# A change to a kernel

A Trainium2 kernel in raw Bass. Each change is traced through the code before it is run; then its result is given, and at the end why.

## The inputs

The reference program's inputs, by name, type and shape:

~~~text
x: float32 [16, 128, 256]
ctx_2048: float32 [16, 128, 256]
L0_xattn_Wh: float32 [2, 128, 128]
L0_xattn_wg_w: float32 [256, 256]
L0_xattn_wo_w: float32 [256, 256]
L0_xattn_gn_gamma: float32 [256]
L0_xattn_gn_beta: float32 [256]
L0_ffn_gate_w: float32 [8, 256]
L0_ffn_w_gate: float32 [8, 256, 176]
L0_ffn_w_up: float32 [8, 256, 176]
L0_ffn_w_down: float32 [8, 176, 256]
L0_ffn_shgate_w: float32 [256]
L0_ffn_shw_gate: float32 [256, 352]
L0_ffn_shw_up: float32 [256, 352]
L0_ffn_shw_down: float32 [352, 256]
L1_xattn_theta_w: float32 [64, 128]
L1_xattn_theta_b: float32 [64]
L1_xattn_phi_w: float32 [64, 128]
L1_xattn_phi_b: float32 [64]
L1_xattn_g_w: float32 [64, 128]
L1_xattn_g_b: float32 [64]
L1_xattn_ln_gamma: float32 [64, 256]
L1_xattn_ln_beta: float32 [64, 256]
L1_xattn_out_w: float32 [128, 64]
L1_xattn_out_b: float32 [128]
L1_ffn_w_gate: float32 [1024, 256]
L1_ffn_w_up: float32 [1024, 256]
L1_ffn_w_down: float32 [256, 1024]
~~~

## The kernel

This version passes the check below. Parts that the changes do not touch are left out, as marked.

~~~python
from contextlib import ExitStack
import concourse.bass as bass
from concourse import mybir
ALU = mybir.AluOpType
ACT = mybir.ActivationFunctionType
AX = mybir.AxisListType
F32 = mybir.dt.float32
F32R = mybir.dt.float32r
BF16 = mybir.dt.bfloat16
P = 128
NB = 16
D = 256
DC = D // P
HEADS, HD = 2, 128
NE, HE, HS = 8, 176, 352
HID = NE * HE + HS
NCH = -(-HID // P)
CH = [min(P, HID - P * j) for j in range(NCH)]
NROUTE = NE + 1
GT = 4
NG = NB // GT
GN = GT * P
# ... lines 23 to 52 left out
    def sb(self, name, shape, dt=F32, stack=None):
        return (stack or self.stack).enter_context(self.nc.sbuf_tensor(name, shape, dt))
# ... lines 55 to 64 left out
    def __init__(self, core, name, rows=P):
# ... lines 66 to 76 left out
def norm_stats(dve, n, src, t, u, base=0):
    dve.bn_stats(n.stats[:, u], src).then_inc(n.stats_done[u], 1)
def stats_landed(dve, n, t, u, base=0):
    if not isinstance(t, int):
        dve.wait_ge(n.stats_done[u], t + base + 1)
def norm_aggr(dve, n, t, u, eps, base=0):
    if isinstance(t, int):
        dve.wait_ge(n.stats_done[u], t + base + 1)
    dve.bn_aggr(n.mv[:, u], n.stats[:, u]).then_inc(n.mv_done[u], 1)
    dve.wait_ge(n.mv_done[u], t + base + 1)
    dve.wait_ge(n.rstd_done[u], t + base)
    dve.tensor_scalar(n.ve[:, u:u + 1], n.mv[:, u, 1:2], eps, None, ALU.add).then_inc(n.ve_done[u], 1)
def norm_rstd(pool, n, half, t, u, base=0):
    pool.wait_ge(n.ve_done[u], t + base + 1)
    pool.tensor_tensor(n.rstd[:, u:u + 1], n.ve[:, u:u + 1], half[:, u:u + 1], ALU.pow).then_inc(n.rstd_done[u], 1)
def normalise(dve, n, out, src, t, u, base=0):
    dve.wait_ge(n.rstd_done[u], t + base + 1)
    dve.tensor_scalar(out, src, n.mv[:, u, 0:1], n.rstd[:, u:u + 1], ALU.subtract, ALU.mult).then_inc(n.h_done[u], 1)
def program(nc, a, out, upto="all"):
    with ExitStack() as stack:
        whole = Core(nc, stack)
        bank = [stack.enter_context(nc.psum_tensor(f"bank{i}", [P, 512], F32)) for i in range(8)]
        x = whole.sb("x", [P, NB, D])
        ident = whole.sb("ident", [P, P])
        identb = whole.sb("identb", [P, P], BF16)
        half = whole.sb("half", [P, 2])
        kept = whole.sb("kept", [P, NB, D])
        late_w = whole.sb("late_w", [P, 3, IC * D])
        wabs_part = whole.sb("wabs_part", [P, NG, 3])
        late_in = whole.sem("late_in")
        late = (kept, late_w, wabs_part, late_in)
        with ExitStack() as part:
            first_layers(nc, a, Core(nc, part), bank, x, ident, identb, half, late)
        if upto == "B":
            with nc.Block() as block:
                @block.sync
                def _(sp):
                    done = nc.alloc_semaphore(name="done")
                    sp.dma_start(out["x2"], x[:]).then_inc(done, 16)
                    sp.wait_ge(done, 16)
            return
        with ExitStack() as part:
            last_layers(nc, a, out, Core(nc, part), bank, x, ident, half, late)
def first_layers(nc, a, core, bank, x, ident, identb, half, late):
    sb, sem, sem2 = core.sb, core.sem, core.sem2
    h = sb("h", [P, 2, D])
    ln, gn = Norm(core, "ln"), Norm(core, "gn")
    s1 = ExitStack()
    v, late_w, wabs_part, late_in = late
    w = late_w[:, 0:2].rearrange("p i (b d) -> p (i b) d", b=NB // 2)
    w_raw = late_w[:, 2, 0:2 * WSTEP].rearrange("p (u n) -> p u n", u=2)
    ctxT = late_w[:, 2, 2 * WSTEP:2 * WSTEP + 2 * D].rearrange("p (u h s) -> p u h s", u=2, h=HEADS)
    s2 = ExitStack()
    w_hi = sb("w_hi", [P, WPACK], F32R, s2)
    w_lo = sb("w_lo", [P, WPACK], F32R, s2)
    h2_hi = sb("h2_hi", [P, NB, DC, P], F32R, s2)
# ... lines 133 to 139 stand in the diff
    wh = sb("wh", [P, HEADS, HD], F32, s3)
    whT = sb("whT", [P, HEADS, HD], F32, s3)
    whwh = sb("whwh", [P, HEADS, HD], F32, s3)
    wg = sb("wg", [P, DC, D], F32, s3)
    wo = sb("wo", [P, DC, D], F32, s3)
    decayT = sb("decayT", [P, HEADS, P], F32, s3)
    attT = sb("attT", [P, HEADS, P], F32, s3)
    gamma = sb("gamma", [P, D], F32, s3)
    beta = sb("beta", [P, D], F32, s3)
    nmr = sb("nmr", [P, 2], F32, s3)
    router = sb("router", [P, DC, P], F32, s3)
    router_hi = sb("router_hi", [P, DC, P], F32R, s3)
    router_lo = sb("router_lo", [P, DC, P], F32R, s3)
    y = sb("y", [P, 2, D], F32, s3)
    prod = sb("prod", [P, 2, D], F32, s3)
    prodT = sb("prodT", [P, 2, DC, P], F32, s3)
    s3.close()
    s5 = ExitStack()
    silu_g = sb("silu_g", [P, 2, GN], F32, s5)
    act_f = sb("act_f", [P, 2, GN], F32, s5)
    act_hi = sb("act_hi", [P, 2, GN], F32R, s5)
    act_lo = sb("act_lo", [P, 2, GN], F32R, s5)
    gate3 = sb("gate3", [P, NB, 3 * NROUTE], BF16, s5)
    s5.close()
    lgT = v[0:NROUTE, :, 0:P]
    lg = v[:, :, P:P + NROUTE]
# ... lines 166 to 172 stand in the diff
    middle = w[:, :, P + 48:P + 49]
    s2.close()
    s1.close()
    consts_in = sem("consts_in")
    cast_in = sem("cast_in")
    x_in = sem2("x_in")
    ctxT_in = sem2("ctxT_in")
    wraw_in = sem2("wraw_in")
    exponents = sem("exponents")
    wh_ready = sem("wh_ready")
    whwh_done = sem("whwh_done")
    hT_done = sem2("hT_done")
    hT_copied = sem2("hT_copied")
    v_done = sem2("v_done")
    v_copied = sem2("v_copied")
    r_done = sem2("r_done")
    r_copied = sem2("r_copied")
    w_done = sem2("w_done")
    w_copied = sem2("w_copied")
    scored = sem2("scored")
    whi_done = sem2("whi_done")
    wlo_done = sem2("wlo_done")
    att_masked = sem("att_masked")
    att_done = sem("att_done")
    router_split = sem("router_split")
    o_done = sem2("o_done")
    nmr_done = sem2("nmr_done")
    y_done = sem2("y_done")
    yg_done = sem2("yg_done")
    yb_done = sem2("yb_done")
    prod_done = sem2("prod_done")
    prodT_done = sem2("prodT_done")
    prodT_copied = sem2("prodT_copied")
    delta_done = sem2("delta_done")
    x1_done = sem2("x1_done")
    h2T_done = sem2("h2T_done")
    h2hi_done = sem2("h2hi_done")
    h2lo_done = sem2("h2lo_done")
    logitsT_done = sem("logitsT_done")
    logitsT_copied = sem("logitsT_copied")
    logits_done = sem("logits_done")
    routing = sem("routing")
    tanh_done = sem("tanh_done")
    gate3_done = sem("gate3_done")
    gatesT_done = sem("gatesT_done")
    gatesT_copied = sem("gatesT_copied")
    g_done = sem2("g_done")
    u_done = sem2("u_done")
    spread_done = sem2("spread_done")
    silu_done = sem2("silu_done")
    su_done = sem2("su_done")
    act_done = sem2("act_done")
    acthi_done = sem2("acthi_done")
    actlo_done = sem2("actlo_done")
    down_done = sem2("down_done")
    x2_done = sem("x2_done")
    psT, psV, psR, psW = [bank[0], bank[1]], bank[2], bank[3], bank[4]
    psS = [bank[5], bank[6]]
    psO, psPT, psD, psHT = [bank[0], bank[1]], bank[2], bank[3], [bank[4], bank[7]]
    psG, psU, psC, psY = bank[0:2], bank[2:4], bank[4:6], bank[6:8]
    def tokens(ap, g, c):
# ... lines 234 to 245 stand in the diff
            sp.dma_start(entry(x[:], t, u), a["x"].rearrange("(t u) p d -> t u p d", u=2)[bass.ds(t, 1), u].rearrange("o p d -> p (o d)")).then_inc(x_in[u], 16)
        def load_ctxT(t, u):
            sp.wait_ge(ctxT_in[u], 16 * t)
            sp.wait_ge(scored[u], t)
            sp.dma_start(ctxT[:, u], a["ctxT"].rearrange("p (t u) h s -> p t u h s", u=2)[:, bass.ds(t, 1), u].rearrange("p o h s -> p (o h) s")).then_inc(ctxT_in[u], 16)
        steps(sp, NB, [(0, load_x), (2, load_ctxT)])
        for u in range(2):
            sp.wait_ge(wlo_done[u], NB // 2)
        sp.wait_ge(gatesT_copied, 2)
        sp.dma_start(v[:], a["ctx"].rearrange("b p d -> p b d")).then_inc(late_in, 16)
        for i, src in enumerate(("qgate", "qup", "qdown")):
# ... lines 257 to 263 stand in the diff
            dve.wait_ge(x_in[u], 16 * (t + 1))
            dve.wait_ge(ln.h_done[u], t)
            norm_stats(dve, ln, entry(x[:], t, u), t, u)
        def s_aggr(t, u):
            norm_aggr(dve, ln, t, u, LN_EPS)
        def s_h(t, u):
            stats_landed(dve, ln, t + u, 1 - u)
            dve.wait_ge(hT_done[u], t)
            normalise(dve, ln, h[:, u], entry(x[:], t, u), t, u)
        def s_w(t, u):
            dve.wait_ge(w_done[u], t + 1)
            dve.tensor_scalar(entry(w[:], t, u), psW[:, 0:D], 0.0, None, ALU.max).then_inc(w_copied[u], 1)
        steps(dve, NB, [(3, s_w), (0, s_stats), (1, s_h), (0, s_aggr)])
        for u in range(2):
            dve.wait_ge(scored[u], NB // 2)
        for k in range(HEADS):
            dve.tensor_tensor(attT[:, k], psS[k][:, 0:P], decayT[:, k], ALU.mult).then_inc(att_masked, 1)
        dve.wait_ge(att_masked, HEADS)
        dve.scalar_tensor_tensor(out=attT[:], in0=attT[:], scalar=-1.0, in1=attT[:], op0=ALU.mult, op1=ALU.max).then_inc(att_masked, 1)
        dve.wait_ge(att_masked, HEADS + 1)
        dve.tensor_scalar(attT[:], attT[:], 1.0, None, ALU.max).then_inc(att_done, 1)
        def s_h2(t, u):
            dve.wait_ge(h2T_done[u], t)
            if not isinstance(t, int):
                dve.wait_ge(x1_done[u], t + 2)
            normalise(dve, ln, h[:, u], entry(x[:], t, u), t, u, NB // 2)
        def s_prod(t, u):
            stats_landed(dve, ln, t - 1, u, NB // 2)
            dve.wait_ge(yb_done[u], t + 1)
            dve.wait_ge(prodT_done[u], t)
            dve.tensor_tensor(prod[:, u], y[:, u], entry(w[:], t, u), ALU.mult).then_inc(prod_done[u], 1)
        def s_x1(t, u):
            dve.wait_ge(delta_done[u], t + 1)
            dve.tensor_tensor(entry(x[:], t, u), psD[:, 0:D], entry(x[:], t, u), ALU.add).then_inc(x1_done[u], 1)
        def s_stats2(t, u):
            if isinstance(t, int):
                dve.wait_ge(x1_done[u], t + 1)
            norm_stats(dve, ln, entry(x[:], t, u), t, u, NB // 2)
        def s_lo(t, u):
            dve.wait_ge(h2hi_done[u], t + 1)
            dve.tensor_tensor(entry(h2_lo[:], t, u), two(psHT[u]), entry(h2_hi[:], t, u).bitcast(F32),
                              ALU.subtract).then_inc(h2lo_done[u], 1)
        def s_aggr2(t, u):
            norm_aggr(dve, ln, t, u, LN_EPS, NB // 2)
        def s_gstats(t, u):
            dve.wait_ge(o_done[u], t + 1)
            norm_stats(dve, gn, psO[u][:, 0:D], t, u)
        def s_nmr(t, u):
            stats_landed(dve, gn, t + u, 1 - u)
            dve.wait_ge(gn.rstd_done[u], t + 1)
            dve.wait_ge(y_done[u], t)
            dve.scalar_tensor_tensor(out=nmr[:, u:u + 1], in0=gn.mv[:, u, 0:1], scalar=-1.0, in1=gn.rstd[:, u:u + 1],
                                     op0=ALU.mult, op1=ALU.mult).then_inc(nmr_done[u], 1)
# ... lines 317 to 337 stand in the diff
        then(dve.tensor_reduce(middle, mine, AX.X, ALU.add))
        then(dve.tensor_tensor(gate[:, :, 0:NE], lg[:, :, 0:NE], middle.to_broadcast([P, NB, NE]), ALU.subtract))
        then(dve.tensor_scalar(gate[:, :, NE:NROUTE], lg[:, :, NE:NROUTE], 0.5, None, ALU.mult))
        dve.wait_ge(tanh_done, 1)
        then(dve.scalar_tensor_tensor(out=gate, in0=gate, scalar=1.0, in1=chosen, op0=ALU.add, op1=ALU.mult))
        for q in range(3):
            part = gate3[:, :, q * NROUTE:(q + 1) * NROUTE]
            then(dve.tensor_copy(part, gate if q == 0 else rest))
            if q < 2:
                then(dve.tensor_tensor(rest, gate if q == 0 else rest, part, ALU.subtract))
# ... lines 348 to 358 stand in the diff
            dve.wait_ge(u_done[u], n + 1)
            dve.wait_ge(acthi_done[u], n + 1)
            dve.wait_ge(actlo_done[u], n + 1)
            dve.tensor_tensor(act_f[0:m, u], silu_g[0:m, u], psU[u][0:m, :], ALU.mult).then_inc(su_done[u], 1)
            dve.wait_ge(su_done[u], n + 2)
            dve.wait_ge(spread_done[u], n + 1)
            dve.tensor_tensor(act_f[0:m, u], act_f[0:m, u], psC[u][0:m, :], ALU.mult).then_inc(act_done[u], 1)
        def add_down(g):
            dve.wait_ge(down_done[0], 7 * g + 8)
            dve.wait_ge(down_done[1], 7 * g + 8)
            for k in range(2):
                xs = x[:].rearrange("p (g i) d -> p g i d", g=NG)[:, bass.ds(g, 1), 2 * k:2 * k + 2].rearrange("p o i d -> p (o i d)")
                dve.tensor_tensor(xs, psY[k][:, :], xs, ALU.add).then_inc(x2_done, 1)
        def group(g):
            for j in range(2, NCH):
                weigh(g, j)
            dve.wait_ge(late_in, 4 * 16)
            dve.tensor_reduce(wabs_part[:, bass.ds(g, 1)].rearrange("p o i -> p (o i)"),
                              late_w[:].rearrange("p i (g n) -> p g i n", g=NG)[:, bass.ds(g, 1)].rearrange("p o i n -> p (o i) n"),
                              AX.X, ALU.add, apply_absolute_value=True)
        weigh(0, 0)
        weigh(0, 1)
        with dve.Fori(0, NG - 1) as g:
            group(g)
            weigh(g + 1, 0)
            weigh(g + 1, 1)
            add_down(g)
        group(NG - 1)
        add_down(NG - 1)
    @block.gpsimd
    def _(pool):
        pool.dma_start(identb[:], a["ident"]).then_inc(cast_in, 16)
        pool.dma_start(spread[:], a["spread"]).then_inc(cast_in, 16)
        pool.memset(half[:], -0.5).then_inc(exponents, 1)
        pool.wait_ge(exponents, 1)
        def s_rstd(t, u):
            norm_rstd(pool, ln, half, t, u)
        def s_wlo(t, u):
            pool.wait_ge(whi_done[u], t + 1)
            pool.tensor_tensor(entry(w_lo[:].rearrange("p (b n) -> p b n", b=NB), t, u), w_raw[:, u],
                               entry(w_hi[:].rearrange("p (b n) -> p b n", b=NB), t, u).bitcast(F32), ALU.subtract).then_inc(wlo_done[u], 1)
        steps(pool, NB, [(0, s_rstd), (1, s_wlo)])
        pool.wait_ge(router_split, 1)
        pool.tensor_tensor(router_lo[:], router[:], router_hi[:].bitcast(F32), ALU.subtract).then_inc(router_split, 1)
        def s_rstd2(t, u):
            norm_rstd(pool, ln, half, t, u, NB // 2)
        def s_yg(t, u):
            pool.wait_ge(y_done[u], t + 1)
            pool.tensor_tensor(y[:, u], y[:, u], gamma[:], ALU.mult).then_inc(yg_done[u], 1)
        def s_yb(t, u):
            pool.wait_ge(yg_done[u], t + 1)
            pool.tensor_tensor(y[:, u], y[:, u], beta[:], ALU.add).then_inc(yb_done[u], 1)
        def s_grstd(t, u):
            pool.wait_ge(y_done[u], t)
            norm_rstd(pool, gn, half, t, u)
        steps(pool, NB, [(0, s_grstd), (1, s_yg), (5, s_rstd2), (1, s_yb)])
        for u in range(2):
            pool.sem_inc(actlo_done[u], 1)
        def low(g, j):
            u, n, m = j % 2, 7 * g + j // 2, CH[j]
            pool.wait_ge(acthi_done[u], n + 2)
            pool.tensor_tensor(act_lo[0:m, u], act_f[0:m, u], act_hi[0:m, u].bitcast(F32), ALU.subtract).then_inc(actlo_done[u], 1)
        with pool.Fori(0, NG) as g:
            for j in range(NCH):
                low(g, j)
    @block.scalar
    def _(act):
        def s_hT(t, u):
            act.wait_ge(hT_done[u], t + 1)
            act.wait_ge(w_done[u], t)
            act.activation(hT[:, u], two(psT[u]), ACT.Copy).then_inc(hT_copied[u], 1)
        def s_v(t, u):
            act.wait_ge(v_done[u], t + 1)
            act.activation(entry(v[:], t, u), psV[:, 0:D], ACT.Copy).then_inc(v_copied[u], 1)
        def s_r(t, u):
            act.wait_ge(r_done[u], t + 1)
            act.wait_ge(scored[u], t)
            act.activation(r[:, u], two(psR), ACT.Copy).then_inc(r_copied[u], 1)
        def load_wraw(t, u):
            act.wait_ge(wraw_in[u], 16 * t)
            act.wait_ge(wlo_done[u], t)
            act.dma_start(w_raw[:, u], a["wpack"].rearrange("p (t u n) -> p t u n", u=2, n=WSTEP)[:, bass.ds(t, 1), u].rearrange("p o n -> p (o n)")).then_inc(wraw_in[u], 16)
        def s_whi(t, u):
            act.wait_ge(wraw_in[u], 16 * (t + 1))
            act.activation(entry(w_hi[:].rearrange("p (b n) -> p b n", b=NB), t, u), w_raw[:, u], ACT.Copy).then_inc(whi_done[u], 1)
        steps(act, NB, [(0, load_wraw), (1, s_whi), (1, s_v), (1, s_r), (0, s_hT)])
        act.activation(router_hi[:], router[:], ACT.Copy).then_inc(router_split, 1)
        def s_h2hi(t, u):
            act.wait_ge(h2T_done[u], t + 1)
            act.activation(entry(h2_hi[:], t, u), two(psHT[u]), ACT.Copy).then_inc(h2hi_done[u], 1)
        def s_prodT(t, u):
            act.wait_ge(prodT_done[u], t + 1)
            act.wait_ge(delta_done[u], t)
            act.activation(prodT[:, u], two(psPT), ACT.Copy).then_inc(prodT_copied[u], 1)
        def s_y(t, u):
            act.wait_ge(nmr_done[u], t + 1)
            act.wait_ge(prod_done[u], t)
# ... lines 456 to 469 stand in the diff
            act.wait_ge(su_done[u], n + 1)
            act.activation(silu_g[0:m, u], psG[u][0:m, :], ACT.Silu).then_inc(silu_done[u], 1)
        def high(g, j):
            u, n, m = j % 2, 7 * g + j // 2, CH[j]
            act.wait_ge(act_done[u], n + 2)
            act.wait_ge(down_done[u], n + 1)
            act.activation(act_hi[0:m, u], act_f[0:m, u], ACT.Copy).then_inc(acthi_done[u], 1)
        with act.Fori(0, NG) as g:
            for j in range(NCH):
                silu(g, j)
# ... lines 480 to 486 stand in the diff
        pe.wait_ge(wh_ready, 1)
        def s_T(t, u):
            pe.wait_ge(ln.h_done[u], t + 1)
            pe.wait_ge(hT_copied[u], t)
            for c in range(DC):
                mm = pe.transpose(psT[u][:, c * P:(c + 1) * P], h[:, u, c * P:(c + 1) * P], ident[:])
            mm.then_inc(hT_done[u], 1)
        def s_v(t, u):
            pe.wait_ge(ctxT_in[u], 16 * (t + 1))
            pe.wait_ge(v_copied[1 - u], t + u)
            for k in range(HEADS):
                mm = pe.matmul(psV[:, k * P:(k + 1) * P], ctxT[:, u, k], wh[:, k], start=True, stop=True)
            mm.then_inc(v_done[u], 1)
        def s_r(t, u):
            pe.wait_ge(hT_copied[u], t + 1)
            pe.wait_ge(r_copied[1 - u], t + u)
            for k in range(HEADS):
                mm = pe.matmul(psR[:, k * P:(k + 1) * P], whwh[:, k], hT[:, u, k], start=True, stop=True)
            mm.then_inc(r_done[u], 1)
        def s_w(t, u):
            pe.wait_ge(w_copied[1 - u], t + u)
            for c in range(DC):
                mm = pe.matmul(psW[:, 0:D], hT[:, u, c], wg[:, c], start=(c == 0), stop=(c == DC - 1))
            mm.then_inc(w_done[u], 1)
        def s_score(t, u):
            pe.wait_ge(r_copied[u], t + 1)
            first = isinstance(t, int) and t == 0 and u == 0
            last = isinstance(t, int) and t == NB // 2 - 1 and u == 1
            for k in range(HEADS):
                mm = pe.matmul(psS[k][:, 0:P], ctxT[:, u, k], r[:, u, k], start=first, stop=last, skip_group_check=True)
            mm.then_inc(scored[u], 1)
        steps(pe, NB, [(0, s_T), (1, s_score), (0, s_v), (0, s_r), (0, s_w)], peel=4)
        def s_h2T(t, u):
            pe.wait_ge(ln.h_done[u], t + NB // 2 + 1)
            pe.wait_ge(h2lo_done[u], t)
            for c in range(DC):
                mm = pe.transpose(psHT[u][:, c * P:(c + 1) * P], h[:, u, c * P:(c + 1) * P], ident[:])
            mm.then_inc(h2T_done[u], 1)
        def s_wo(t, u):
            pe.wait_ge(prodT_copied[u], t + 1)
            pe.wait_ge(x1_done[1 - u], t + u)
            for c in range(DC):
                mm = pe.matmul(psD[:, 0:D], prodT[:, u, c], wo[:, c], start=(c == 0), stop=(c == DC - 1))
            mm.then_inc(delta_done[u], 1)
        def s_pT(t, u):
            pe.wait_ge(prod_done[u], t + 1)
            pe.wait_ge(prodT_copied[1 - u], t + u)
            for c in range(DC):
                mm = pe.transpose(psPT[:, c * P:(c + 1) * P], prod[:, u, c * P:(c + 1) * P], ident[:])
            mm.then_inc(prodT_done[u], 1)
        def s_o(t, u):
            pe.wait_ge(y_done[u], t)
            for k in range(HEADS):
                mm = pe.matmul(psO[u][:, k * HD:(k + 1) * HD], attT[:, k], entry(v[:], t, u)[:, k * HD:(k + 1) * HD],
                               start=True, stop=True)
            mm.then_inc(o_done[u], 1)
        for u in range(2):
            pe.wait_ge(v_copied[u], NB // 2)
            pe.wait_ge(w_copied[u], NB // 2)
# ... lines 546 to 554 stand in the diff
            for c in range(DC):
                for wt, xt in ((router_hi, h2_hi), (router_hi, h2_lo), (router_lo, h2_hi)):
                    mm = pe.matmul(bank[5 + g % 2][:, :], wt[:, c], xt[:, GT * g:GT * (g + 1), c], start=(n == 0), stop=(n == 5))
                    n += 1
# ... lines 559 to 572 stand in the diff
            u, n, m = j % 2, 7 * g + j // 2, CH[j]
            pe.wait_ge(act_done[u], n + 1)
            for ps, base, free, done in ((psG, 0, silu_done, g_done), (psU, DC * HID, su_done, u_done)):
                pe.wait_ge(free[u], n + 1)
                i = 0
                for c in range(DC):
                    cols = base + c * HID + j * P
                    for wt, xt in ((w_hi, h2_hi), (w_hi, h2_lo), (w_lo, h2_hi)):
# ... lines 581 to 586 stand in the diff
            u, n, m = j % 2, 7 * g + j // 2, CH[j]
            pe.wait_ge(actlo_done[u], n + 2)
            if j == 0:
                pe.wait_ge(x2_done, 2 * g + 1)
            cols = 2 * DC * HID + j * D
            for i in range(GT):
                for q, (at, wt) in enumerate(((act_hi, w_hi), (act_hi, w_lo), (act_lo, w_hi))):
                    mm = pe.matmul(psY[i // 2][:, (i % 2) * D:(i % 2 + 1) * D], at[0:m, u, i * P:(i + 1) * P], wt[0:m, cols:cols + D],
                                   start=(j == 0 and q == 0 and i % 2 == 0), stop=(j == NCH - 1 and q == 2 and i % 2 == 1),
                                   skip_group_check=True)
# ... lines 597 to 611 stand in the diff
def last_layers(nc, a, out, core, bank, x, ident, half, late):
    sb, sem, sem2 = core.sb, core.sem, core.sem2
    ctxn, late_w, wabs_part, late_in = late
    h = sb("h_late", [P, 2, D])
    ln = Norm(core, "ln_late")
    lnq = Norm(core, "ln_quant")
    thetaw = sb("thetaw", [P, P])
    gphiw = sb("gphiw", [P, P])
    outw = sb("outw", [P, P])
    projb = sb("projb", [P, 2])
    gb = sb("gb", [LAT, 1])
    outb = sb("outb", [P, 1])
    lngamma, lnbeta = (sb(n, [LAT, D]) for n in ("lngamma", "lnbeta"))
    mean64 = sb("mean64", [LAT, P])
    gphi = sb("gphi", [P, 2, D])
    theta = sb("theta", [P, 2, D])
    gx = sb("gx", [P, 2, 2, LAT])
    negmax = sb("negmax", [P, 2, 2])
    prob = sb("prob", [P, 2, 2, D])
    probsum = sb("probsum", [P, 2, 2])
    probinv = sb("probinv", [P, 2, 2])
    probT = sb("probT", [P, 2, 2, D])
    tx = sb("tx", [LAT, 2, D])
    tstats = sb("tstats", [LAT, 2, 6])
    tmv = sb("tmv", [LAT, 2, 2])
    tall = sb("tall", [LAT, 2, 2])
    tneg = sb("tneg", [LAT, 2])
    tve = sb("tve", [LAT, 2])
    trstd = sb("trstd", [LAT, 2])
    ty = sb("ty", [LAT, 2, D])
    th = sb("th", [P, 2, D])
    xc = sb("xc", [P, 2, D])
    wabs = sb("wabs", [P, 4])
    ones = sb("ones", [P, P])
    wscale = sb("wscale", [P, 4])
    thr = sb("thr", [P, 2, 3])
    wneg = sb("wneg", [P, 2, 3, P])
    wq = sb("wq", [P, 3, IC * D], BF16)
    hmax = sb("hmax", [P, 2, 3])
    yscale = sb("yscale", [P, 2, 3])
    qf = sb("qf", [P, 2, D])
    xqT = sb("xqT", [P, 2, DC, P], BF16)
    silu2 = sb("silu2", [P, 2, INNER])
    gu = sb("gu", [P, 2, INNER])
    gus = sb("gus", [P, 2, 4])
    oscale = sb("oscale", [P, 2])
    hqT = sb("hqT", [P, 2, IC, P], BF16)
    x4 = sb("x4", [P, 2, D])
    roundc = sb("roundc", [P, 2])
    small_in = sem("small_in")
    late_set = sem("late_set")
    wabs_done = sem("wabs_done")
    wtotal_done = sem("wtotal_done")
    wscale_done = sem("wscale_done")
# ... lines 666 to 707 left out
    psProj, psScore, psProbT, psTx, psOut, psGx, psMean = bank[0], bank[1:3], bank[3], bank[4], bank[5], bank[6], bank[7]
    psXq, psGate, psUp, psHq, psDown = bank[0], bank[1:3], bank[3:5], bank[5:7], bank[7]
# ... lines 710 to 713 left out
    def _(sp):
        for dst, src in ((gphiw, "gphiw"), (thetaw, "thetaw"), (projb, "projb"), (gb, "gb"), (outb, "outb"), (lngamma, "lngamma"),
                         (lnbeta, "lnbeta"), (outw, "outw")):
            sp.dma_start(dst[:], a[src]).then_inc(small_in, 16)
# ... lines 718 to 724 left out
    def _(dve):
        dve.tensor_reduce(wabs[:, 0:3], wabs_part[:].rearrange("p g i -> p i g"), AX.X, ALU.add).then_inc(wabs_done, 1)
# ... lines 727 to 729 left out
        dve.tensor_scalar(wscale[:, 0:2], psMean[:, 0:2], 1.0 / (INNER * D), Q_EPS, ALU.mult, ALU.add).then_inc(wscale_done, 1)
        dve.tensor_scalar(wscale[:, 3:4], psMean[:, 2:3], 1.0 / (INNER * D), Q_EPS, ALU.mult, ALU.add).then_inc(wscale_done, 1)
        dve.wait_ge(wscale_done, 2)
        for k, half_scale in enumerate((0.5, -0.5)):
            dve.tensor_scalar(thr[:, k, 0:2], wscale[:, 0:2], half_scale, None, ALU.mult).then_inc(wscale_done, 1)
            dve.tensor_scalar(thr[:, k, 2:3], wscale[:, 3:4], half_scale, None, ALU.mult).then_inc(wscale_done, 1)
        dve.tensor_scalar(wscale[:, 2:3], wscale[:, 1:2], 1.0 / 127.0, None, ALU.mult).then_inc(wscale_done, 1)
# ... lines 737 to 756 left out
        def c_var(t, u):
# ... lines 758 to 762 left out
            dve.scalar_tensor_tensor(out=tneg[:, u:u + 1], in0=tall[:, u, 0:1], scalar=tall[:, u, 0:1], in1=tall[:, u, 1:2],
                                     op0=ALU.mult, op1=ALU.subtract).then_inc(tstep[u], 1)
            dve.wait_ge(tstep[u], 4 * t + 4)
            dve.tensor_scalar(tve[:, u:u + 1], tneg[:, u:u + 1], -1.0, LN_EPS, ALU.mult, ALU.add).then_inc(tve_done[u], 1)
        def c_taggr(t, u):
# ... lines 768 to 771 left out
            dve.scalar_tensor_tensor(out=tmv[:, u, 1:2], in0=tmv[:, u, 0:1], scalar=tmv[:, u, 0:1], in1=tmv[:, u, 1:2],
                                     op0=ALU.mult, op1=ALU.add).then_inc(tstep[u], 1)
        def c_y1(t, u):
            dve.wait_ge(th_done[u], t)
            dve.wait_ge(tstep[u], 4 * t + 3)
            dve.scalar_tensor_tensor(out=ty[:, u], in0=tx[:, u], scalar=tall[:, u, 0:1], in1=lngamma[:],
                                     op0=ALU.subtract, op1=ALU.mult).then_inc(ty_done[u], 1)
        def c_y2(t, u):
            dve.wait_ge(ty_done[u], 2 * t + 1)
            dve.wait_ge(trstd_done[u], t + 1)
            dve.scalar_tensor_tensor(out=ty[:, u], in0=ty[:, u], scalar=trstd[:, u:u + 1], in1=lnbeta[:],
                                     op0=ALU.mult, op1=ALU.add).then_inc(ty_done[u], 1)
        def c_x3(t, u):
            dve.wait_ge(out_done[u], t + 1)
            dve.wait_ge(xc_done[u], t + 1)
            dve.scalar_tensor_tensor(out=entry(x[:], t, u), in0=psOut[:, 0:D], scalar=outb[:, 0:1], in1=xc[:, u],
                                     op0=ALU.add, op1=ALU.add).then_inc(x3_done[u], 1)
# ... lines 789 to 793 left out
        def c_wq(t, u):
            dve.wait_ge(wneg_done[u], t + 1)
            for i in range(3):
                op = dve.scalar_tensor_tensor(out=entry(wq[:, i].rearrange("p (b n) -> p b n", b=NB), t, u),
                                              in0=entry(late_w[:, i].rearrange("p (b n) -> p b n", b=NB), t, u), scalar=thr[:, 0, i:i + 1],
                                              in1=wneg[:, u, i], op0=ALU.is_gt, op1=ALU.subtract)
# ... lines 800 to 814 left out
        def d_hscale(t, u):
            dve.wait_ge(hmax_done[u], 3 * t + 1)
            dve.tensor_scalar(hmax[:, u, 1:2], hmax[:, u, 0:1], 1.0 / 127.0, Q_EPS, ALU.mult, ALU.add).then_inc(hmax_done[u], 1)
# ... lines 818 to 820 left out
            dve.tensor_scalar(yscale[:, u], wscale[:, 0:3], hmax[:, u, 1:2], None, ALU.mult).then_inc(qscale_done[u], 1)
        def d_gu(k):
            def stage(t, u):
# ... lines 824 to 826 left out
                dve.tensor_tensor(gu[:, u, k * 512:(k + 1) * 512], psUp[k][:, :], silu2[:, u, k * 512:(k + 1) * 512],
                                  ALU.mult).then_inc(gu_done[u], 1)
# ... lines 829 to 832 left out
        def d_guscale(t, u):
            dve.wait_ge(gumax_done[u], t + 1)
            dve.wait_ge(qscale_done[u], t + 1)
            dve.tensor_scalar(gus[:, u, 1:2], gus[:, u, 0:1], yscale[:, u, 2:3], Q_EPS, ALU.mult, ALU.add).then_inc(guscale_done[u], 1)
            dve.wait_ge(guscale_done[u], 4 * t + 1)
            dve.reciprocal(gus[:, u, 2:3], gus[:, u, 1:2]).then_inc(guscale_done[u], 1)
            dve.tensor_scalar(oscale[:, u:u + 1], gus[:, u, 1:2], wscale[:, 3:4], None, ALU.mult).then_inc(guscale_done[u], 1)
            dve.wait_ge(guscale_done[u], 4 * t + 3)
            dve.tensor_scalar(gus[:, u, 3:4], gus[:, u, 2:3], yscale[:, u, 1:2], None, ALU.mult).then_inc(guscale_done[u], 1)
        def d_x4(t, u):
            dve.wait_ge(down2_done[u], t + 1)
            dve.wait_ge(stored[u], 16 * t)
            dve.scalar_tensor_tensor(out=x4[:, u], in0=psDown[:, 0:D], scalar=oscale[:, u:u + 1], in1=entry(x[:], t, u),
                                     op0=ALU.mult, op1=ALU.add).then_inc(x4_done[u], 1)
# ... lines 847 to 849 left out
    def _(pool):
        pool.memset(ones[:], 1.0).then_inc(late_set, 1)
# ... lines 852 to 855 left out
        def c_prob(t, u):
            pool.wait_ge(inv_done[u], t + 1)
            pool.tensor_tensor(prob[:, u], prob[:, u], probinv[:, u].unsqueeze(2).to_broadcast([P, 2, D]), ALU.mult).then_inc(prob_done[u], 1)
        def c_xc(t, u):
            pool.wait_ge(x3_done[u], t)
            pool.tensor_tensor(xc[:, u], entry(x[:], t, u), entry(ctxn[:], t, u), ALU.add).then_inc(xc_done[u], 1)
# ... lines 862 to 869 left out
    def _(act):
# ... lines 871 to 879 left out
        def c_gx(t, u):
            act.wait_ge(gx_psum[u], t + 1)
            act.wait_ge(pv_done[u], t)
            act.activation(gx[:, u], two(psGx)[:, :, 0:LAT], ACT.Copy).then_inc(gx_copied[u], 1)
# ... lines 884 to 891 left out
        def c_probT(t, u):
            act.wait_ge(probT_done[u], t + 1)
            act.wait_ge(pv_done[u], t)
            act.activation(probT[:, u], two(psProbT, 512), ACT.Copy).then_inc(probT_copied[u], 1)
# ... lines 896 to 932 left out
    def _(pe):
        pe.wait_ge(late_set, 5)
        pe.wait_ge(wabs_done, 1)
        pe.matmul(psMean[:, 0:3], ones[:], wabs[:, 0:3], start=True, stop=True).then_inc(wtotal_done, 1)
# ... lines 937 to 943 left out
        def c_gx(t, u):
            pe.wait_ge(proj_copied[u], 2 * t + 1)
            pe.wait_ge(gx_copied[1 - u], t + u)
            for k in range(2):
                mm = pe.transpose(psGx[:, k * P:(k + 1) * P], gphi[:, u, k * P:(k + 1) * P], ident[:])
# ... lines 949 to 955 left out
        def c_probT(t, u):
            pe.wait_ge(prob_done[u], t + 1)
            pe.wait_ge(probT_copied[1 - u], t + u)
            for sh in range(2):
                for th_ in range(2):
                    mm = pe.transpose(psProbT[:, sh * D + th_ * P:sh * D + (th_ + 1) * P], prob[:, u, th_, sh * P:(sh + 1) * P], ident[:])
# ... lines 962 to 981 left out
        def d_xqT(t, u):
            pe.wait_ge(qf_done[u], t + 1)
            pe.wait_ge(xqT_copied[1 - u], t + u)
            for c in range(DC):
                mm = pe.transpose(psXq[:, c * P:(c + 1) * P], qf[:, u, c * P:(c + 1) * P], ident[:])
# ... lines 987 to 1000 left out
        def d_hqT(k):
            def stage(t, u):
                pe.wait_ge(guround_done[u], t + 1)
                pe.wait_ge(hqT_copied[1 - u], 2 * (t + u))
                for c in range(4):
                    n = (4 * k + c) * P
                    mm = pe.transpose(psHq[k][:, c * P:(c + 1) * P], silu2[:, u, n:n + P], ident[:])
# ... lines 1008 to 1013 left out
                mm = pe.matmul(psDown[:, 0:D], hqT[:, u, c], wq[:, 2, c * D:(c + 1) * D], start=(c == 0), stop=(c == IC - 1))
            mm.then_inc(down2_done[u], 1)
        steps(pe, NB, [(1, d_up), (3, d_down), (2, d_hqT(1)), (0, d_xqT), (2, d_hqT(0)), (0, d_gate)])
def kernel(x, ctx_2048, L0_xattn_Wh, L0_xattn_wg_w, L0_xattn_wo_w, L0_xattn_gn_gamma, L0_xattn_gn_beta,
           L0_ffn_gate_w, L0_ffn_w_gate, L0_ffn_w_up, L0_ffn_w_down, L0_ffn_shgate_w, L0_ffn_shw_gate,
           L0_ffn_shw_up, L0_ffn_shw_down, L1_xattn_theta_w, L1_xattn_theta_b, L1_xattn_phi_w,
           L1_xattn_phi_b, L1_xattn_g_w, L1_xattn_g_b, L1_xattn_ln_gamma, L1_xattn_ln_beta,
           L1_xattn_out_w, L1_xattn_out_b, L1_ffn_w_gate, L1_ffn_w_up, L1_ffn_w_down):
    import numpy as np
    import concourse.bacc as bacc
    from concourse.bass_utils import run_bass_kernel_spmd
    arr = np.asarray
    c = np.ascontiguousarray
    def rows(m):
        return c(m.reshape(-1, P, m.shape[1]).transpose(1, 0, 2))
    def side(experts, shared):
        return np.concatenate([arr(experts).transpose(1, 0, 2).reshape(D, -1), arr(shared)], 1)
    down = np.concatenate([arr(L0_ffn_w_down).reshape(-1, D), arr(L0_ffn_shw_down), np.zeros((NCH * P - HID, D), np.float32)], 0)
    gates = np.concatenate([arr(L0_ffn_gate_w), arr(L0_ffn_shgate_w)[None], np.zeros((P - NROUTE, D), np.float32)], 0)
    wh = arr(L0_xattn_Wh)
    none = np.zeros((P, P - LAT), np.float32)
    arrays = {
        "x": c(arr(x)), "ctx": c(arr(ctx_2048)),
        "ctxT": c(arr(ctx_2048).reshape(NB, P, HEADS, HD).transpose(3, 0, 2, 1)),
        "wh": c(wh.transpose(1, 0, 2)), "whT": c(wh.transpose(2, 0, 1)),
        "wg": rows(arr(L0_xattn_wg_w)), "wo": rows(arr(L0_xattn_wo_w)),
        "gamma": c(np.broadcast_to(arr(L0_xattn_gn_gamma), (P, D))),
        "beta": c(np.broadcast_to(arr(L0_xattn_gn_beta), (P, D))),
        "wpack": c(np.concatenate([rows(m).reshape(P, -1) for m in
                                   (side(L0_ffn_w_gate, L0_ffn_shw_gate), side(L0_ffn_w_up, L0_ffn_shw_up), down)], 1)),
        "router": rows(c(gates.T)),
        "thetaw": c(np.concatenate([none, arr(L1_xattn_theta_w).T], 1)),
        "gphiw": c(np.concatenate([arr(L1_xattn_g_w).T, arr(L1_xattn_phi_w).T], 1)),
        "outw": c(np.concatenate([arr(L1_xattn_out_w).T, none.T], 0)),
        "projb": c(np.stack([np.concatenate([none[0], arr(b)]) for b in (L1_xattn_theta_b, L1_xattn_phi_b)], 1)),
        "gb": c(arr(L1_xattn_g_b)[:, None]), "outb": c(arr(L1_xattn_out_b)[:, None]),
        "lngamma": c(arr(L1_xattn_ln_gamma)), "lnbeta": c(arr(L1_xattn_ln_beta)),
        "qgate": rows(arr(L1_ffn_w_gate).T), "qup": rows(arr(L1_ffn_w_up).T), "qdown": rows(arr(L1_ffn_w_down).T),
        **constants(),
    }
    nc = bacc.Bacc("TRN2", target_bir_lowering=False, num_devices=1)
    aps = {k: nc.dram_tensor(f"in_{k}", m.shape, mybir.dt.from_np(m.dtype), kind="ExternalInput").ap() for k, m in arrays.items()}
    out = nc.dram_tensor("out", (NB, P, D), F32, kind="ExternalOutput").ap()
    program(nc, aps, out)
    r = run_bass_kernel_spmd(nc, [{f"in_{k}": m for k, m in arrays.items()}], core_ids=[0])
    return r.results[0]["out"]
def constants():
    import numpy as np
    gamma = 1.0 - 2.0 ** (-5.0 - np.arange(HEADS))
    late = np.arange(P)[None, :] - np.arange(P)[:, None]
    mask = np.where(late[None] <= 0, gamma[:, None, None] ** late[None].astype(np.float64), 0.0)
    mask = mask / np.sqrt(mask.sum(-1))[:, None, :]
    spread = np.zeros((3, NROUTE, NCH * P), np.float32)
# ... lines 1067 to 1076 stand in the diff
~~~

## The check

Each version is built for the chip and then run in the instruction-level simulator with its race detector on. The run must end, and the outputs must be finite and agree with the reference within bounds. A version can fail by a data race, a semaphore race, a deadlock, NaN or inf, wrong values, a read of memory that it has not written, or a refusal by the build. The simulator fills memory that was never written with NaN and refuses most reads of bytes that still belong to an earlier tile. The race detector takes semaphore waits and drains, with what follows from them, as order. Queue order serves between TensorE's matmuls and transposes, except in the row-tile case below; on another engine it does not order a compute instruction's write after an earlier compute instruction's read, whatever the distance. It also counts as data races, when nothing orders them, two engines on one PSUM bank and 32-partition quadrant, reads included; two matmuls from different row tiles of one tiling mode into one bank and quadrant; and two Pool instructions in which different Q7 cores both read or both write the same 16 partitions, the cores being counted from each operand's start partition. A wait on an engine's compute instruction covers its earlier compute instructions. Most reads of SBUF or PSUM bytes last written under another tensor's name are refused, padding included.

## Change 1, to the kernel above

~~~diff
--- before.py
+++ after.py
@@ -133,7 +133,6 @@
     h2_lo = sb("h2_lo", [P, NB, DC, P], F32R, s2)
     gates = sb("gates", [3 * NROUTE, NB, P], BF16, s2)
     spread = sb("spread", [3 * NROUTE, NCH * P], BF16, s2)
-    before = sb("before", [P, NE, NE], F32, s2)
     s3 = ExitStack()
     hT = sb("hT", [P, 2, DC, P], F32, s3)
     r = sb("r", [P, 2, HEADS, P], F32, s3)
@@ -166,7 +165,6 @@
     gate = v[:, :, P + 16:P + 16 + NROUTE]
     rest = v[:, :, P + 32:P + 32 + NROUTE]
     above = w[:, :, 0:NE * NE].rearrange("p b (e f) -> p b e f", e=NE)
-    equal = w[:, :, NE * NE:2 * NE * NE].rearrange("p b (e f) -> p b e f", e=NE)
     rank = w[:, :, P:P + NE]
     chosen = w[:, :, P + 16:P + 16 + NROUTE]
     mine = w[:, :, P + 32:P + 32 + NE]
@@ -234,12 +232,12 @@
         return ap[:].rearrange("p (g b) c s -> p g b c s", g=NG)[:, bass.ds(g, 1), :, c].rearrange("p o b s -> p (o b) s")
     core.stack.callback(core.end)
     block = core.stack.enter_context(nc.Block())
-    ROUTED = 12
+    ROUTED = 9
     @block.sync
     def _(sp):
         for dst, src in ((ident, "ident"), (whT, "whT"), (wh, "wh")):
             sp.dma_start(dst[:], a[src]).then_inc(consts_in, 16)
-        for dst, src in ((wg, "wg"), (decayT, "decayT"), (wo, "wo"), (gamma, "gamma"), (beta, "beta"), (router, "router"), (before, "before")):
+        for dst, src in ((wg, "wg"), (decayT, "decayT"), (wo, "wo"), (gamma, "gamma"), (beta, "beta"), (router, "router")):
             sp.dma_start(dst[:], a[src]).then_inc(consts_in, 16)
         def load_x(t, u):
             sp.wait_ge(x_in[u], 16 * t)
@@ -257,7 +255,7 @@
             sp.dma_start(late_w[:, i], a[src].rearrange("p c n -> p (c n)")).then_inc(late_in, 16)
     @block.vector
     def _(dve):
-        dve.wait_ge(consts_in, 10 * 16)
+        dve.wait_ge(consts_in, 9 * 16)
         dve.wait_ge(whwh_done, 1)
         dve.tensor_copy(whwh[:], two(bank[0])).then_inc(wh_ready, 1)
         def s_stats(t, u):
@@ -317,21 +315,26 @@
         def s_gaggr(t, u):
             norm_aggr(dve, gn, t, u, GN_EPS)
         steps(dve, NB, [(0, s_gstats), (1, s_nmr), (0, s_gaggr), (4, s_x1), (6, s_h2), (4, s_stats2), (2, s_prod), (4, s_aggr2), (7, s_lo)])
+        for u in range(2):
+            dve.sem_inc(su_done[u], 1)
+            dve.sem_inc(act_done[u], 1)
+        dve.sem_inc(x2_done, 1)
         step = [0]
         def then(op):
             step[0] += 1
             op.then_inc(routing, 1)
             dve.wait_ge(routing, step[0])
+        dve.memset(chosen, 0.5)
+        then(dve.memset(above, 0.0))
         dve.wait_ge(logits_done, 1)
-        then(dve.tensor_copy(lg, bank[0][:, 0:16 * NB].rearrange("p (b e) -> p b e", b=NB)[:, :, 0:NROUTE]))
-        other = lg[:, :, 0:NE].unsqueeze(2).to_broadcast([P, NB, NE, NE])
-        own = lg[:, :, 0:NE].unsqueeze(3).to_broadcast([P, NB, NE, NE])
-        dve.memset(chosen, 0.5).then_inc(routing, 1)
-        dve.tensor_tensor(above, other, own, ALU.is_gt).then_inc(routing, 1)
-        step[0] += 2
-        then(dve.tensor_tensor(equal, other, own, ALU.is_equal))
-        then(dve.tensor_tensor(equal, equal, before[:].unsqueeze(1).to_broadcast([P, NB, NE, NE]), ALU.mult))
-        then(dve.tensor_tensor(above, above, equal, ALU.add))
+        then(dve.tensor_copy(lg, bank[7][:, 0:16 * NB].rearrange("p (b e) -> p b e", b=NB)[:, :, 0:NROUTE]))
+        for e in range(NE):
+            own = lg[:, :, e:e + 1]
+            if e:
+                op = dve.tensor_tensor(above[:, :, e, 0:e], lg[:, :, 0:e], own.to_broadcast([P, NB, e]), ALU.is_ge)
+            if e < NE - 1:
+                op = dve.tensor_tensor(above[:, :, e, e + 1:NE], lg[:, :, e + 1:NE], own.to_broadcast([P, NB, NE - 1 - e]), ALU.is_gt)
+        then(op)
         then(dve.tensor_reduce(rank, above, AX.X, ALU.add))
         then(dve.tensor_scalar(chosen[:, :, 0:NE], rank, 2.0, 0.5, ALU.is_lt, ALU.mult))
         then(dve.tensor_tensor(mine, chosen[:, :, 0:NE], lg[:, :, 0:NE], ALU.mult))
@@ -348,11 +351,7 @@
         dve.sem_inc(gate3_done, 1)
         dve.wait_ge(gatesT_done, 1)
         for k in range(2):
-            dve.tensor_copy(gates[:, 8 * k:8 * (k + 1)], bank[2 + k][0:3 * NROUTE, :].bitcast(BF16).rearrange("q (b s) -> q b s", b=8)).then_inc(gatesT_copied, 1)
-        for u in range(2):
-            dve.sem_inc(su_done[u], 1)
-            dve.sem_inc(act_done[u], 1)
-        dve.sem_inc(x2_done, 1)
+            dve.tensor_copy(gates[:, 8 * k:8 * (k + 1)], bank[4 + k][0:3 * NROUTE, :].bitcast(BF16).rearrange("q (b s) -> q b s", b=8)).then_inc(gatesT_copied, 1)
         def weigh(g, j):
             u, n, m = j % 2, 7 * g + j // 2, CH[j]
             dve.wait_ge(silu_done[u], n + 2)
@@ -456,14 +455,14 @@
             act.activation(y[:, u], psO[u][:, 0:D], ACT.Identity, bias=nmr[:, u:u + 1],
                            scale=gn.rstd[:, u:u + 1]).then_inc(y_done[u], 1)
         steps(act, NB, [(7, s_h2hi), (0, s_y), (2, s_prodT)])
+        for u in range(2):
+            act.sem_inc(silu_done[u], 1)
+            act.sem_inc(acthi_done[u], 1)
         for g in range(NG):
             act.wait_ge(logitsT_done, g + 1)
             act.activation(lgT[:, GT * g:GT * (g + 1)], bank[5 + g % 2][0:NROUTE, :].rearrange("q (b s) -> q b s", b=GT), ACT.Copy).then_inc(logitsT_copied, 1)
         act.wait_ge(routing, ROUTED)
         act.activation(gate, gate, ACT.Tanh).then_inc(tanh_done, 1)
-        for u in range(2):
-            act.sem_inc(silu_done[u], 1)
-            act.sem_inc(acthi_done[u], 1)
         def silu(g, j):
             u, n, m = j % 2, 7 * g + j // 2, CH[j]
             act.wait_ge(g_done[u], n + 1)
@@ -480,7 +479,7 @@
                 high(g, j)
     @block.tensor
     def _(pe):
-        pe.wait_ge(consts_in, 10 * 16)
+        pe.wait_ge(consts_in, 9 * 16)
         for k in range(HEADS):
             mm = pe.matmul(bank[0][:, k * P:(k + 1) * P], whT[:, k], whT[:, k], start=True, stop=True)
         mm.then_inc(whwh_done, 1)
@@ -546,9 +545,9 @@
         pe.wait_ge(att_done, 1)
         steps(pe, NB, [(4, s_pT), (0, s_o), (4, s_wo), (7, s_h2T)])
         pe.wait_ge(router_split, 2)
-        for u in range(2):
-            pe.wait_ge(h2lo_done[u], NB // 2)
         for g in range(NG):
+            for u in range(2):
+                pe.wait_ge(h2lo_done[u], GT // 2 * (g + 1))
             if g >= 2:
                 pe.wait_ge(logitsT_copied, g - 1)
             n = 0
@@ -559,14 +558,8 @@
             mm.then_inc(logitsT_done, 1)
         pe.wait_ge(logitsT_copied, NG)
         for b in range(NB):
-            mm = pe.transpose(bank[0][:, 16 * b:16 * b + NROUTE], lgT[:, b], ident[0:NROUTE, 0:NROUTE])
+            mm = pe.transpose(bank[7][:, 16 * b:16 * b + NROUTE], lgT[:, b], ident[0:NROUTE, 0:NROUTE])
         mm.then_inc(logits_done, 1)
-        pe.wait_ge(gate3_done, 1)
-        pe.wait_ge(cast_in, 32)
-        for b in range(NB):
-            mm = pe.transpose(bank[2 + b // 8][0:3 * NROUTE, :].bitcast(BF16)[:, (b % 8) * P:(b % 8 + 1) * P], gate3[:, b], identb[:])
-        mm.then_inc(gatesT_done, 1)
-        pe.wait_ge(gatesT_copied, 2)
         for u in range(2):
             pe.sem_inc(down_done[u], 1)
         def up(g, j):
@@ -581,6 +574,8 @@
                         mm = pe.matmul(ps[u][0:m, :], wt[:, cols:cols + m], tokens(xt, g, c), start=(i == 0), stop=(i == 5))
                         i += 1
                 mm.then_inc(done[u], 1)
+        def spread_gates(g, j):
+            u, m = j % 2, CH[j]
             pe.matmul(psC[u][0:m, :], spread[:, j * P:j * P + m], gates[:].rearrange("q (g b) s -> q g (b s)", g=NG)[:, bass.ds(g, 1)].rearrange("q o n -> q (o n)"),
                       start=True, stop=True).then_inc(spread_done[u], 1)
         def down(g, j):
@@ -597,15 +592,26 @@
             mm.then_inc(down_done[u], 1)
         up(0, 0)
         up(0, 1)
+        pe.wait_ge(gate3_done, 1)
+        pe.wait_ge(cast_in, 32)
+        for b in range(NB):
+            mm = pe.transpose(bank[4 + b // 8][0:3 * NROUTE, :].bitcast(BF16)[:, (b % 8) * P:(b % 8 + 1) * P], gate3[:, b], identb[:])
+        mm.then_inc(gatesT_done, 1)
+        pe.wait_ge(gatesT_copied, 2)
+        spread_gates(0, 0)
+        spread_gates(0, 1)
         with pe.Fori(0, NG - 1) as g:
             for j in range(2, NCH):
                 up(g, j)
+                spread_gates(g, j)
                 down(g, j - 2)
             for j in range(2):
                 up(g + 1, j)
+                spread_gates(g + 1, j)
                 down(g, NCH - 2 + j)
         for j in range(2, NCH):
             up(NG - 1, j)
+            spread_gates(NG - 1, j)
             down(NG - 1, j - 2)
         for j in range(2):
             down(NG - 1, NCH - 2 + j)
@@ -1067,10 +1073,8 @@
     for e in range(NE):
         spread[:, e, e * HE:(e + 1) * HE] = 1.0
     spread[:, NE, NE * HE:HID] = 1.0
-    before = np.broadcast_to(np.tril(np.ones((NE, NE), np.float32), -1), (P, NE, NE))
     return {
         "ident": np.eye(P, dtype=np.float32),
         "decayT": np.ascontiguousarray((mask / np.sqrt(HD)).transpose(2, 0, 1).astype(np.float32)),
         "spread": spread.reshape(3 * NROUTE, NCH * P),
-        "before": np.ascontiguousarray(before),
     }
~~~

### Trace

**1. Hunks in order.**
- The tensor `before` (256 B per partition, stack s2) goes, and so does the view `equal`.
- `ROUTED` goes from 12 to 9. The `before` load goes, and the two `consts_in` waits fall to 9*16.
- On DVE, the `sem_inc`s of `su_done`, `act_done` and `x2_done` move ahead of the routing. `chosen` and `above` are memset before `logits_done`. `lg` is read from bank 7, and `above` is filled by 14 small compares.
- `gates` is read from banks 4 and 5.
- On ACT, the `silu_done` and `acthi_done` increments move ahead of the `lgT` copies.
- On PE, `h2lo_done` waits are per group, logits transposes go to bank 7, `up(0,0)` and `up(0,1)` precede the gate transposes (banks 4, 5), and `spread_gates` is split from `up`.
- In constants, `before` goes.

**2. Counts.** The sync queue loads 3 + 6 = 9 tensors on `consts_in`, and both waits ask for 9*16. `routing` goes: above memset 1, lg copy 2, last compare 3, rank 4, chosen 5, mine 6, middle 7, gate subtract 8, gate half 9. ACT waits for 9 and then takes Tanh of `gate`, which is complete at 9. No printed line names `before` or `equal` any more.

**3. Does the early memset overwrite `w` while it is still read?** `chosen` and `above` are views of `w`, which `s_prod` reads on the same DVE queue, and queue order there does not cover a write after a read. The last `s_x1`, t=7 u=1, waits `delta_done[1]` >= 8. That comes from `s_wo`, which waits `prodT_copied[1]` >= 8, from an ACT copy behind `prodT_done`, from `s_pT`, which waits `prod_done[1]` >= 8. So DVE has waited on its own last `s_prod` through PE and ACT before the memsets. The older writes by `s_w` are behind the same chain. No other engine reads these columns, and the late_w DMA waits `gatesT_copied` 2, after all of them.

**4. The memset of `chosen` has no increment.** The `above` memset behind it increments `routing` and is waited on, which covers the earlier instruction. The ninth column stays 0.5 and the first eight are rewritten at routing 5. The two regions are columns 144:153 and 0:64, disjoint.

**5. The compares.** For e=0 only `above[:, :, 0, 1:8]` is written with is_gt. For e=3, f 0..2 uses is_ge and f 4..7 uses is_gt. For e=7 only is_ge over f 0..6 runs, and that is the `op` handed to `then`, the last one issued. Entries written are disjoint, and each follows the waited memset and the waited lg copy. The diagonal stays 0 from the memset, so the reduce reads nothing unwritten. The old form was gt plus equal times the strict lower triangle, that is ties count where f < e; the new form gives the same 0/1 matrix. The shapes are [P,16,e] against a broadcast [P,16,1]; both SBUF inputs start at partition 0, so the different-quadrant hazard the Trainium skill describes for VectorE does not arise.

**6. PE logits with per-group waits.** Group g reads blocks 4g..4g+3, which are t = 2g, 2g+1 for both u. The wait is `h2lo_done[u]` >= 2(g+1): 2, 4, 6, 8. `s_lo` waits `h2hi_done`, so the hi half is there too. Banks 5 and 6 had scores, whose DVE reads precede `att_done`. At g=2 and 3 the `logitsT_copied` wait frees the bank. ACT's `lgT` writes fall on `v`, which `s_o` read; `logitsT_done` covers those PE instructions.

**7. Bank 7 for logits.** It was `psHT[1]`, read by ACT `s_h2hi` and DVE `s_lo`; after g=3 PE has `h2lo_done` 8 for both, so the readers are finished. Later `down(0,0)` writes banks 6 and 7 while `x2_done` was raised before the lg copy: is the bank 7 read still open? `down(0,0)` also waits `actlo_done[0]` >= 2, from pool `low`, from ACT `high`, which waits `act_done[0]` >= 2, from `weigh(0,0)`, later on DVE than the waited lg copy. The chain closes it; bank 6 is closed by `logitsT_copied`.

**8. Early `up(0,0)` and `up(0,1)`.** They write banks 0..3, with the waits `act_done`, `silu_done`, `su_done` >= 1 met by `sem_inc`s that complete no earlier engine work. Are the older reads finished? Banks 0 and 1 (`psO`) were read by DVE gstats and ACT `s_y`, bank 2 by ACT `s_prodT`, bank 3 by DVE `s_x1`. The last `s_h2hi` ends the ACT steps and is waited on by the last `s_lo`, whose `h2lo_done` 8 PE waited. It covers ACT and DVE work before it. The lg copy no longer reads bank 0, so nothing on DVE meets those writes.

**9. Gate transposes in banks 4 and 5.** Bank 4 was `psHT[0]`, closed by `h2lo_done[0]` 8; bank 5 held logitsT, closed by `logitsT_copied` 4. DVE reads them after `gatesT_done`; PE waits `gatesT_copied` 2 before `spread_gates(0,0)` writes bank 4. While ACT runs `silu(0,0)` on bank 0, PE writes bank 4: different banks. The 27-row spread matmul starts at row 0 like its predecessors, and a wait separates them.

**10. Later spreads.** `spread_gates(g, j)` has no wait of its own. It follows `up(g, j)`, which waits `act_done[u]` >= n+1. For (0,2), n=1, value 2, meaning `weigh(0,0)` has read `psC[0]`. For (1,0), n=7, value 8: the initial 1 and seven weighs, the last being (0,12). For the last, (3,13), n=27, value 28. Every reuse is covered.

**11. Deadlock.** PE issues two `up`s, then waits `gate3_done`. DVE needs `logits_done` (already issued by PE) and `tanh_done`; ACT needs routing 9 only. ACT then runs `silu(0,0)` once `g_done` is there. `weigh(0,0)` needs `silu_done` 2, `u_done` 1, `spread_done` 1, `acthi_done` 1 and `actlo_done` 1, all reachable. `up(0,2)` needs `weigh(0,0)` only. No cycle appears.

**12. Aliased s5 buffers.** Removing `before` shifts s3 and s5 together. `gate3` overlies router data, whose last readers precede `logits_done`. `silu_g`, `act_f`, `act_hi` and `act_lo` are still first written behind `g_done`, `silu_done`, `act_done` and `acthi_done` chains that pass the logits. The moved increments alone release no writer onto s3 bytes: `up` writes PSUM only, `silu` also waits `g_done`, and `weigh` also waits `silu_done` >= 2.

**13. Semaphores.** Each moved increment stays with its engine: DVE for `su_done`, `act_done` and `x2_done`, ACT for the other two. No wait gains a second source.

**14. Weighing.** No fault was found. The riskiest new access is `up(0, j)` into banks 0..3 ahead of the routing, closed by `pe.wait_ge(h2lo_done[u], GT // 2 * (g + 1))` at g=3; next is bank 7, closed by the `actlo_done` wait in `down`. The forecast is a pass.

Verdict before the run: it passes the check (chance of passing: 88 in 100).

### Result

The version passed the check.

## Why change 1 passed

A near version failed with a data race:

~~~text
PsumBankConflict: PSUM bank conflict (core 0): PE WRITE(bank4) and the earlier Activation READ(bank4) both use PSUM bank 4, partitions 0-31, and nothing orders them: the earlier instruction is Activation instruction #128 and engine PE is only synchronized with Activation instructions through #127.
Prior Instruction I-1513 : ACT Activation wait:S[h2T_done0]>=8 out=[dt.float32r@h2_hi_set+3584:[[4096, 128], [1, 256]]] in=[dt.float32@bank4_set:[[512, 128], [1, 256]], 0, 1, 0] func=ActivationFunctionType.Copy  update:S[h2hi_done0]++1
[cut]
~~~

From that version to this one (the hunks that bear on the fault; 4 others are left out):

~~~diff
--- before.py
+++ after.py
@@ -456,12 +456,12 @@
                            scale=gn.rstd[:, u:u + 1]).then_inc(y_done[u], 1)
         steps(act, NB, [(7, s_h2hi), (0, s_y), (2, s_prodT)])
-        for g in range(NG):
-            act.wait_ge(logitsT_done, g + 1)
-            act.activation(lgT[:, GT * g:GT * (g + 1)], bank[4 + g % 2][0:NROUTE, :].rearrange("q (b s) -> q b s", b=GT), ACT.Copy).then_inc(logitsT_copied, 1)
-        act.wait_ge(routing, ROUTED)
-        act.activation(gate, gate, ACT.Tanh).then_inc(tanh_done, 1)
         for u in range(2):
             act.sem_inc(silu_done[u], 1)
             act.sem_inc(acthi_done[u], 1)
+        for g in range(NG):
+            act.wait_ge(logitsT_done, g + 1)
+            act.activation(lgT[:, GT * g:GT * (g + 1)], bank[5 + g % 2][0:NROUTE, :].rearrange("q (b s) -> q b s", b=GT), ACT.Copy).then_inc(logitsT_copied, 1)
+        act.wait_ge(routing, ROUTED)
+        act.activation(gate, gate, ACT.Tanh).then_inc(tanh_done, 1)
         def silu(g, j):
             u, n, m = j % 2, 7 * g + j // 2, CH[j]
@@ -554,10 +554,10 @@
             for c in range(DC):
                 for wt, xt in ((router_hi, h2_hi), (router_hi, h2_lo), (router_lo, h2_hi)):
-                    mm = pe.matmul(bank[4 + g % 2][:, :], wt[:, c], xt[:, GT * g:GT * (g + 1), c], start=(n == 0), stop=(n == 5))
+                    mm = pe.matmul(bank[5 + g % 2][:, :], wt[:, c], xt[:, GT * g:GT * (g + 1), c], start=(n == 0), stop=(n == 5))
                     n += 1
             mm.then_inc(logitsT_done, 1)
         pe.wait_ge(logitsT_copied, NG)
         for b in range(NB):
-            mm = pe.transpose(bank[6][:, 16 * b:16 * b + NROUTE], lgT[:, b], ident[0:NROUTE, 0:NROUTE])
+            mm = pe.transpose(bank[7][:, 16 * b:16 * b + NROUTE], lgT[:, b], ident[0:NROUTE, 0:NROUTE])
         mm.then_inc(logits_done, 1)
         for u in range(2):
~~~

The easiest place to break was the first logits matmul. Change 1 replaces the full wait on `h2lo_done` with `pe.wait_ge(h2lo_done[u], GT // 2 * (g + 1))`, which is only 2 at g=0. It holds because that matmul writes `bank[5 + g % 2]`, banks 5 and 6. Those were the score banks, and DVE finished reading them before `att_done`.

The near version wrote `bank[4 + g % 2]`. Bank 4 is `psHT[0]`, and the message names I-1513, the t=7, u=0 run of `s_h2hi`, as its reader. PE's `s_h2T(7, 1)` had waited `h2lo_done[1]` >= 7, likely what covers Activation #127. The g=0 wait for 2 adds nothing, so #128 stays unordered. The message does not print the PE instruction; likely it is the g=0 matmul. The kernel before the change waited for `NB // 2` = 8 on both sides and also used banks 5 and 6.

In the passing version bank 4 is next written by the gate transposes, and bank 7, `psHT[1]`, by the logits transposes. Both follow the g=3 wait for 8.

The deciding rule, two engines on one bank and quadrant with nothing ordering them, is in the message, and the PSUM skill page states the same hazard for the chip.

The trace in hindsight. Step 6 decided it: it gives the waits as 2, 4, 6, 8 and places the logits in banks 5 and 6, whose score reads "precede `att_done`". Steps 7 and 9 close the two `psHT` banks with the wait for 8. Recounted: nine `consts_in` loads, 14 compares, `routing` 9 before Tanh, `act_done` values 2, 8 and 28. The pass settles, for the simulator, the early `up` writes of step 8 and the memsets of step 3. Step 14 ranks the early `up` writes as riskiest; the near run broke at the logits bank instead, which step 6 had already closed.

To carry over. When one full wait before a loop is split into per-trip waits, check that the PSUM bank written by the first trip is not one whose readers only the last trip's wait covers.
